# A change to a kernel

A Trainium2 kernel in raw Bass. Each change is traced through the code before it is run; then its result is given, and at the end why.

## The inputs

From the reference program:

~~~python
kernel_name = 'mk_conv_attn_hybrid_d2_conv_nchw384_bd3b13'
~~~

The reference program's inputs, by name, type and shape:

~~~text
x: float32 [8, 384, 32, 32]
L0_conv_norm_w: float32 [384]
L0_conv_in_proj_w: float32 [768, 384]
L0_conv_conv1d_w: float32 [384, 4]
L0_conv_conv1d_b: float32 [384]
L0_conv_x_proj_w: float32 [56, 384]
L0_conv_dt_proj_w: float32 [384, 24]
L0_conv_dt_proj_b: float32 [384]
L0_conv_A_log: float32 [384, 16]
L0_conv_D_param: float32 [384]
L0_conv_out_proj_w: float32 [384, 384]
L0_conv_scale_mod: float32 [1]
L0_conv_dw_w: float32 [384, 3, 3]
L0_conv_dw_b: float32 [384]
L0_conv_res_scale: float32 [1]
L1_attn_Wq: float32 [384, 384]
L1_attn_bq: float32 [384]
L1_attn_Wk: float32 [384, 384]
L1_attn_bk: float32 [384]
L1_attn_Wv: float32 [384, 384]
L1_attn_bv: float32 [384]
L1_attn_Wo: float32 [384, 384]
L1_attn_bo: float32 [384]
L1_ffn_c_fc_1: float32 [1536, 32]
L1_ffn_c_fc_2: float32 [1, 12]
L1_ffn_c_proj_1: float32 [32, 1536]
L1_ffn_c_proj_2: float32 [12, 1]
~~~

## The kernel

This version passes the check below. Parts that the changes do not touch are left out, as marked.

~~~python
from contextlib import ExitStack
import concourse.bass as bass
from concourse import mybir
F32 = mybir.dt.float32
BF16 = mybir.dt.bfloat16
ALU = mybir.AluOpType
ACT = mybir.ActivationFunctionType
AX = mybir.AxisListType.X
NB, C, HH, WW = 8, 384, 32, 32
L = HH * WW
KT = C // 128
HALF = L // 2
NS = 16
NTAP = 4
RANK = 24
NH, DH = 6, 64
QT = L // 128
FF = 1536
NF = FF // 128
KI = 32
WP = WW + 2
UP = L + 2 * (NTAP - 1)
ROWS = 2 * NS * KT
DROWS = NS * KT
VK = KT - 1
NG2 = 2 * NS
NHB = 5
YIN = 16 * 2 * NS
LAG = 2
# ... lines 30 to 41 stand in the diff
ITEMS = (
# ... lines 43 to 54 stand in the diff
def slots():
    total = sum(w for _, _, w in ITEMS)
    out, at = [[] for _ in range(ROWS)], 0.0
    for kind, n, w in ITEMS:
        out[min(ROWS - 1, int(at * ROWS / total))].append((kind, n))
        at += w
# ... lines 61 to 67 stand in the diff
    return [(kind, n) for kind, n in SLOTS[r] if kind in STEP or layer1 and (more or kind not in NEXT)]
def hybrid_block(nc, x, chan, scal, k128, k32, w_in, w_x, w_dt, w_out, wq, wk, wv, wo, fc1, fc2, pr1, pr2, kept, bc_rows, out):
    with ExitStack() as ctx:
        def sb(name, shape, dt=F32):
            return ctx.enter_context(nc.sbuf_tensor(name, shape, dt))
        def sem(name):
            return ctx.enter_context(nc.semaphore(name))
        vec = sb("vec", [128, KT, NV])
        consts = sb("consts", [128, 256])
        ident, ones_c = consts[:, 0:128], consts[:, 128:256]
        ident_bf = sb("ident_bf", [128, 128], BF16)
        causal_bf = sb("causal_bf", [128, 128], BF16)
# ... lines 80 to 82 left out
        w_qp, w_ko, v_w = (sb(n, [128, KT, C]) for n in ("w_qp", "w_ko", "v_w"))
        q_w, op_w = w_qp, w_qp
        k_w, o_w = w_ko, w_ko
        fc_bf = sb("fc_bf", [128, FF], BF16)
        mixed = sb("mixed", [128, C])
        dt_w = [mixed[32:32 + RANK, 0:C], mixed[96:96 + RANK, 0:C]]
        kout_w = mixed[64:64 + KI, 0:C]
# ... lines 90 to 96 stand in the diff
        uc_b = sb("uc_b", [128, KT, L])
        y = sb("y", [128, KT, L])
        zs = sb("zs", [128, KT, L])
        hb = [sb(f"hb{i}", [128, L]) for i in range(NHB)]
        b_row = [sb(f"b_row{i}", [128, L]) for i in range(2)]
        c_row = [sb(f"c_row{i}", [128, L]) for i in range(2)]
        narrow = sb("narrow", [128, L])
# ... lines 104 to 106 left out
        early = du_f[:, 0, 0:256]
        xa = sb("xa", [128, KT, L])
        xn_area = sb("xn_area", [128, KT * L])
        area0 = sb("area0", [128, KT * HH * WP + KT * 2 * WP])
        area1 = sb("area1", [128, KT * UP])
        area2 = sb("area2", [128, KT * L])
        prob = sb("prob", [128, L])
        pt = sb("pt", [128, L])
        xr_a, xr_b, xr_rest = pt[:, 0:HALF].bitcast(BF16), pt[:, HALF:L].bitcast(BF16), prob
        def tiled(area):
            return area[:, 0:KT * L].rearrange("p (k t) -> p k t", k=KT)
        ip_w = xn_area[:, 0:KT * 2 * C].rearrange("p (k e) -> p k e", k=KT)
        xnp = area0[:, :].rearrange("p (k h w) -> p k h w", k=KT, h=HH + 2)
        up = area1[:, :].rearrange("p (k t) -> p k t", k=KT)
        uc_f = tiled(area2)
        xnext, xsq, rstd = tiled(area2), tiled(area1), prob
        gate = du_f
        soft = [[hb[0], hb[1], hb[2]], [tiled(area1)[:, k, :] for k in range(KT)]]
        uc = [uc_f, uc_b]
        du = [du_f, uc_b]
# ... lines 127 to 135 stand in the diff
        bc_raw = [pt[64 * d:64 * d + 32, :] for d in range(2)]
        pS = pW[:, 0:2, :].rearrange("p b t -> p (b t)")
        pT = pW[:, 2:4, :].rearrange("p b t -> p (b t)")
        dt_bank = [pBC[0], pBC[1], pS, pT, pS, pT]
        consts_in, prep_act, prep_dve, prep_pe, prep_pool, fc_split = (
            sem(n) for n in ("consts_in", "prep_act", "prep_dve", "prep_pe", "prep_pool", "fc_split"))
        x_in, xn_in, win_in, out_dma, kept_out, kept_in = (
            sem(n) for n in ("x_in", "xn_in", "win_in", "out_dma", "kept_out", "kept_in"))
# ... lines 144 to 150 left out
        dt_ready, relu_done, sp_abs, sp_exp, sp_ready, delta_ready, du_ready = (
            sem(n) for n in ("dt_ready", "relu_done", "sp_abs", "sp_exp", "sp_ready", "delta_ready", "du_ready"))
        da_ready, m1_done, scan_done, m2_done = (
            sem(n) for n in ("da_ready", "m1_done", "scan_done", "m2_done"))
        y_in = [sem(f"y_in{k}") for k in range(KT)]
        bc_out = [sem(f"bc_out{d}") for d in range(2)]
        b_in = [sem(f"b_in{i}") for i in range(2)]
        c_in = [sem(f"c_in{i}") for i in range(2)]
        q_in, k_in, op_in, o_in = (sem(n) for n in ("q_in", "k_in", "op_in", "o_in"))
# ... lines 160 to 169 stand in the diff
        def at(per, b, n):
            v = b * per + n
# ... lines 172 to 181 stand in the diff
            iteration(0, True, False, True)
            with eng.Fori(1, NB - 1) as b:
                iteration(b, True, True, True)
            iteration(NB - 1, True, True, False)
            iteration(NB, False, True, False)
        def rows():
# ... lines 188 to 192 left out
        def _(sp):
# ... lines 194 to 197 left out
            for dst, src in ((vec[:, :, :], chan.rearrange("(k p) v -> p k v", p=128)),
                             (consts[:, :], k128[:, 0:256]), (early[:, :], k128[:, 256:512]),
                             (small[0:1, 0:2], scal[:, :]),
                             (prob[0:KI, 0:2 * C], k32[:, :]),
                             (small[0:12, 2:3], fc2[:, :]),
                             (small[0:12, 3:4], pr2[:, :]),
                             (xp_w[:, :, :], w_x.rearrange("(k p) e -> p k e", p=128)),
                             (dt_w[0], w_dt[:, :]), (dt_w[1], w_dt[:, :]),
# ... lines 206 to 217 stand in the diff
            def load_rows(b, g):
                d, n, s = g // NS, g % NS, g % 2
                sp.wait_ge(m1_done, at(ROWS, b, KT * (g - 1)))
                if g in (0, NS):
                    sp.wait_ge(bc_out[d], at(16, b, 16))
                sp.dma_start(b_row[s][:, :], bc_rows[d, n:n + 1, :].broadcast_to([128, L])).then_inc(b_in[s], 16)
                sp.wait_ge(m2_done, at(ROWS, b, KT * (g - 1)))
                sp.dma_start(c_row[s][:, :], bc_rows[d, NS + n:NS + n + 1, :].broadcast_to([128, L]))\
# ... lines 226 to 244 stand in the diff
                elif (kind, n) == ("mlp_out", 1):
                    sp.wait_ge(x2_ready, at(2, a, 2))
                    sp.dma_start(out[a].rearrange("(k p) t -> p k t", p=128), xa[:, :, :]).then_inc(out_dma, 16)
            def iteration(b, layer0, layer1, more):
                if layer0:
                    sp.wait_ge(xa_ready, at(6, b, 0))
                    sp.dma_start(xres[:, :, :], x[b].rearrange("(k p) t -> p k t", p=128)).then_inc(x_in, 16)
                    store_rows(b, 0)
                    load_rows(b, 0)
                    load_rows(b, 1)
                    sp.wait_ge(xres_ready, at(3, b, 3))
                    sp.dma_start(kept.rearrange("(k p) t -> p k t", p=128), xres[:, :, :]).then_inc(kept_out, 16)
# ... lines 257 to 262 stand in the diff
                            load_rows(b, g)
                        for r in range(KT * (g - 2), KT * (g - 1)):
                            for kind, n in beside(r, layer1, more):
                                beside_rows(kind, n, b, more)
                    sp.wait_ge(da_ready, at(ROWS, b, ROWS))
                    sp.wait_ge(kept_out, at(16, b, 16))
                    sp.dma_start(xres[:, :, :], kept.rearrange("(k p) t -> p k t", p=128)).then_inc(kept_in, 16)
# ... lines 270 to 276 left out
            sp.wait_ge(out_dma, 16 * NB)
            sp.wait_ge(win_in, 16 * (NB - 1))
            sp.wait_ge(xn_in, 16 * NB)
            sp.wait_ge(x_in, 16 * NB)
            sp.wait_ge(kept_out, 16 * NB)
            sp.wait_ge(kept_in, 16 * NB)
            sp.wait_ge(q_in, 16 * NB)
# ... lines 284 to 290 stand in the diff
            rep = prob[0:12, C:2 * C]
            for k in range(KT):
                pe.matmul(pW[:, 0, k:k + 1], rep[:, 128 * k:128 * k + 128], small[0:12, 2:3], start=True, stop=True)
# ... lines 294 to 300 stand in the diff
                    mm = pe.matmul(bank, w[:, k, cols], src[:, k, toks], start=(k == 0), stop=(k == KT - 1))
                mm.then_inc(done, 1)
            def in_project(b, part):
                if part == 0:
                    pe.wait_ge(xn_ready, at(3, b, 3))
                    pe.wait_ge(rstd_ready, at(1, b, 1))
                    pe.wait_ge(win_in, 16 if isinstance(b, int) else at(16, b, 0))
                else:
                    pe.wait_ge(xa_ready, at(6, b, 0))
                for t in range(6 * part, 6 * part + 6):
# ... lines 311 to 315 left out
                    for k in range(KT):
                        mm = pe.matmul(pW[:, t % 4, :], ip_w[:, k, 128 * m:128 * m + 128],
# ... lines 318 to 320 left out
            def average(bank, src, toks, done):
                for k in range(KT):
                    mm = pe.matmul(bank, ones_c, src[:, k, toks], start=(k == 0), stop=(k == KT - 1))
                mm.then_inc(done, 1)
            def step_size(b, d, k):
                g = KT * d + k
                pe.wait_ge(xd_evac, at(4, b, (1, 1, 2, 4, 4, 4)[g]))
                if g < 2:
                    pe.wait_ge(m2_done, at(ROWS, b, 0))
                if g >= 4:
                    pe.wait_ge(relu_done, at(6, b, g - 1))
                    pe.wait_ge(sp_abs, at(6, b, g - 1))
                for c in range(2):
# ... lines 334 to 369 stand in the diff
                    step_size(b, 1, n)
                elif kind == "ln_mean":
                    for c in range(2):
                        if n == 0:
                            pe.wait_ge(xa_ready, at(6, a, 6))
                            pe.wait_ge(relu_done, at(6, latest(b), 6))
                            pe.wait_ge(sp_abs, at(6, latest(b), 6))
# ... lines 377 to 379 left out
                elif kind == "ln_var":
                    for c in range(2):
                        pe.wait_ge(ln_sq, at(4, a, 2 * n + c + 1))
                        average(pW[:, 2 * c + 1, :], sq_of[n],
                                slice(c * HALF, (c + 1) * HALF), ln_var)
                elif kind == "proj":
                    if n == 0:
                        pe.wait_ge(q_in, at(16, a, 16))
                    elif n == 6:
# ... lines 389 to 397 stand in the diff
                                slice(c * HALF, (c + 1) * HALF), pj_ready)
                    else:
                        j = n - 12
                        for k in range(KT):
# ... lines 402 to 443 stand in the diff
                            slice(c * HALF, (c + 1) * HALF), wo_ready)
                elif kind == "mlp_in":
                    pe.wait_ge(ln_xn, at(2, a, 2))
                    pe.wait_ge(ln_xp, at(2, a, 2))
                    for c in range(2):
                        for k in range(KT):
                            mm = pe.matmul(pW[:, c, :], kin_w[:, k, :],
                                           xn2[:, k, c * HALF:(c + 1) * HALF], start=(k == 0), stop=(k == KT - 1))
                        mm.then_inc(xr_ready, 1)
                elif kind == "mlp":
# ... lines 454 to 456 left out
                    def hidden():
# ... lines 458 to 462 left out
                        for f in range(FGRP):
# ... lines 464 to 466 left out
                            mm = pe.matmul(pW[:, f, :], fc_bf[0:2 * KI, 128 * ft:128 * ft + 128],
# ... lines 468 to 471 left out
                    if q >= 1:
# ... lines 473 to 475 left out
                        for f in range(FGRP):
                            ft = FGRP * (q - 1) + f
                            mm = pe.matmul(pW[0:KI, 3, :], pr_w[:, ft, :], hid[:, (g - 1) % 2, f, :],
                                           start=(ft == 0), stop=(ft == NF - 1))
                        mm.then_inc(r_done, 1)
                elif kind == "mlp_out":
                    pe.wait_ge(r_evac, at(2, a, n + 1))
                    for m in range(KT):
                        mm = pe.matmul(pW[:, m, :], kout_w[:, 128 * m:128 * m + 128],
# ... lines 485 to 492 left out
            def iteration(b, layer0, layer1, more):
                if layer0:
# ... lines 495 to 499 left out
                    for d in range(2):
                        pe.wait_ge(uc_ready, at(6, b, 3 * d + 3))
                        for c in range(2):
                            for k in range(KT):
                                mm = pe.matmul(pW[0:56, 2 * d + c, :], xp_w[:, k, :],
# ... lines 505 to 533 left out
        def _(act):
# ... lines 535 to 567 left out
            def tap(b, j):
# ... lines 569 to 576 left out
                dst = gate[:, VK, :] if j == 0 else hb[j % 2][:, :]
                act.activation(dst.rearrange("p (h w) -> p h w", w=WW), win, ACT.Identity,
                               bias=vec[:, VK, V_DWB:V_DWB + 1] if j == 0 else 0.0,
# ... lines 580 to 589 left out
            def item(kind, n, b, early):
# ... lines 591 to 593 left out
                elif kind == "step_in" and not early:
# ... lines 595 to 597 left out
                    act.activation(delta[1][:, n, :], dt_bank[KT + n][:, :], ACT.Relu,
                                   bias=vec[:, n, V_DTB:V_DTB + 1]).then_inc(relu_done, 1)
# ... lines 600 to 609 left out
                elif kind == "ln_scale" and early:
# ... lines 611 to 613 left out
                    for c in range(2):
                        act.wait_ge(ln_var, at(4, a, 2 * n + c + 1))
                        act.activation(prob[:, c * HALF:(c + 1) * HALF], pW[:, 2 * c + 1, :], ACT.Ln,
                                       bias=eps5).then_inc(ln_log, 1)
                    for c in range(2):
                        act.wait_ge(ln_log, at(4, a, 2 * n + c + 1))
                        act.activation(prob[:, c * HALF:(c + 1) * HALF], prob[:, c * HALF:(c + 1) * HALF], ACT.Exp,
                                       scale=-0.5).then_inc(ln_rs, 1)
# ... lines 622 to 628 stand in the diff
                        if n >= 6:
                            act.wait_ge(delta_ready, at(6, latest(b), 6))
                        if n < 6:
                            ev = act.activation(qT[:, m, toks], bank, ACT.Identity, bias=bq_s[:, m:m + 1], scale=0.125)
# ... lines 633 to 671 stand in the diff
                    g = c * NFG + q
                    if q < NFG:
                        act.wait_ge(fc_ready, at(2 * NFG, a, g + 1))
                        if g >= 2:
                            act.wait_ge(r_done, at(2 * NFG, a, g - 1))
                        act.activation(hid[:, g % 2, :, :], pW[:, 0:FGRP, :], ACT.Gelu).then_inc(h_ready, 1)
                    else:
                        act.wait_ge(r_done, at(2 * NFG, a, g))
                        act.copy(rr[:, c * HALF:(c + 1) * HALF], pW[0:KI, 3, :]).then_inc(r_evac, 1)
                elif kind == "next_square" and early:
                    act.wait_ge(xn_in, at(16, b + 1, 16))
                    act.wait_ge(xr_ready, at(2, b, 0))
                    act.wait_ge(cv_step, at(24, b + 1, 0))
                    for k in range(KT):
# ... lines 686 to 692 stand in the diff
            def iteration(b, layer0, layer1, more):
                if layer0:
                    if isinstance(b, int) and b == 0:
# ... lines 696 to 705 left out
                    for d in range(2):
                        for k in range(KT):
                            act.wait_ge(cv_step, at(24, b, 12 * d + 9 + k + 1))
                            act.activation(uc[d][:, k, :], uc[d][:, k, :], ACT.Silu,
                                           bias=vec[:, k, V_CB:V_CB + 1]).then_inc(uc_ready, 1)
# ... lines 711 to 742 left out
        def _(dve):
# ... lines 744 to 757 left out
            dve.tensor_scalar(vec[:, :, V_A:V_A + NS], vec[:, :, V_A:V_A + NS], -1.0, None, ALU.mult)
            dve.tensor_scalar(bq_s, vec[:, :, V_BQ], 0.125, None, ALU.mult)
            dve.wait_ge(prep_pe, 1)
            for k in range(KT):
                dve.tensor_scalar(kin_w[:, k, :].rearrange("p (q i) -> p q i", q=4),
# ... lines 763 to 768 stand in the diff
            dve.tensor_tensor(g_col, small[:, 8:9], small[:, 9:10], ALU.mult).then_inc(prep_dve, 1)
            dve.wait_ge(prep_dve, 2)
            def relu(b, k):
                dve.wait_ge(sp_abs, at(6, b, k + 1))
                dve.wait_ge(da_ready, at(ROWS, b, 0))
                dve.tensor_scalar(delta[0][:, k, :], dt_bank[k][:, :], vec[:, k, V_DTB:V_DTB + 1], 0.0,
                                  ALU.add, ALU.max).then_inc(relu_done, 1)
# ... lines 776 to 835 left out
            def scan_row(b, r, n, k, d):
# ... lines 837 to 839 left out
                dve.tensor_tensor_scan(flow(d, buf), flow(d, buf), flow(d, hb[r % NHB][:, :]), 0.0,
                                       ALU.mult, ALU.add).then_inc(scan_done, 1)
            def output_row(b, r, n, k, d):
                g = NS * d + n
                if k == 0:
                    dve.wait_ge(c_in[g % 2], at(16 * NS, b, 16 * (g // 2 + 1)))
# ... lines 846 to 851 stand in the diff
                    soft_sum(b, 1, n)
                    times_u(b, 1, n)
                elif kind == "ln_mean" and not early:
                    for c in range(2):
                        toks = slice(c * HALF, (c + 1) * HALF)
                        if n == 0:
                            dve.wait_ge(ip_ready, at(12, latest(b), 12))
                        dve.wait_ge(ln_mean, at(4, a, 2 * n + c + 1))
                        dve.tensor_tensor(lnx_of[n][:, :, toks], xa[:, :, toks],
                                          pW[:, 2 * c:2 * c + 1, :].broadcast_to([128, KT, HALF]),
                                          ALU.subtract).then_inc(ln_xc, 1)
                elif kind == "ln_scale" and not early:
                    toks = slice(0, HALF)
                    dve.wait_ge(ln_rs, at(4, a, 2 * n + 1))
# ... lines 866 to 892 stand in the diff
                    dve.wait_ge(wo_ready, at(6, a, n + 1))
                    dve.scalar_tensor_tensor(out=xa[:, m, toks], in0=pW[:, n % 4, :], scalar=vec[:, m, V_BO:V_BO + 1],
                                             in1=xa[:, m, toks], op0=ALU.add, op1=ALU.add).then_inc(wo_add, 1)
                elif kind == "mlp_in" and not early:
                    dve.wait_ge(xr_step, at(5, a, 1))
                    dve.tensor_tensor(xr_rest[:, :], pS, xr_a, ALU.subtract).then_inc(xr_step, 1)
# ... lines 899 to 965 left out
                        item(kind, i, b, False)
            samples(dve, iteration)
        @block.gpsimd
# ... lines 969 to 978 stand in the diff
                                       prob[:, toks].unsqueeze(1).broadcast_to([128, KT, HALF]), ALU.mult)\
                        .then_inc(ln_xp, 1)
            def input_row(b, r, n, k, d):
# ... lines 982 to 1040 left out
def kernel(**inputs):
# ... lines 1042 to 1045 left out
    at = {n[8:]: np.asarray(v) for n, v in inputs.items() if n.startswith("L1_attn_")}
# ... lines 1047 to 1067 left out
    for name, a in arrays.items():
        a = np.ascontiguousarray(a)
        feed[f"in_{name}"] = a
        args.append(nc.dram_tensor(f"in_{name}", a.shape, mybir.dt.from_np(a.dtype), kind="ExternalInput").ap())
# ... lines 1072 to 1077 left out
~~~

## The check

Each version is built for the chip and then run in the instruction-level simulator with its race detector on. The run must end, and the outputs must be finite and agree with the reference within bounds. A version can fail by a data race, a semaphore race, a deadlock, NaN or inf, wrong values, a read of memory that it has not written, or a refusal by the build. The simulator fills memory that was never written with NaN and refuses most reads of bytes that still belong to an earlier tile. The race detector takes semaphore waits and drains, with what follows from them, as order. Queue order serves between TensorE's matmuls and transposes, except in the row-tile case below; on another engine it does not order a compute instruction's write after an earlier compute instruction's read, whatever the distance. It also counts as data races, when nothing orders them, two engines on one PSUM bank and 32-partition quadrant, reads included; two matmuls from different row tiles of one tiling mode into one bank and quadrant; and two Pool instructions in which different Q7 cores both read or both write the same 16 partitions, the cores being counted from each operand's start partition. A wait on an engine's compute instruction covers its earlier compute instructions. Most reads of SBUF or PSUM bytes last written under another tensor's name are refused, padding included.

## Change 1, to the kernel above

~~~diff
--- before.py
+++ after.py
@@ -30,12 +30,41 @@
 (V_NW, V_CB, V_DTB, V_D, V_DWB, V_BQ, V_BK, V_BV, V_BO) = range(9)
 V_CW, V_DW, V_A = 9, 13, 22
 NV = V_A + NS
-GROUPS = []
-for _h in range(0, NH, 2):
-    for _g in (_h, _h + 1):
-        GROUPS += [[(_g, QT - 1, 0)]] + [[(_g, i, 0), (_g, QT - 2 - i, 128 * (i + 1))] for i in range(QT // 2 - 1)]
-    GROUPS.append([(_h, QT // 2 - 1, 0), (_h + 1, QT // 2 - 1, HALF)])
-NG = len(GROUPS)
+SFILL = [
+    [(3, 0, 512)], [(1, 0, 256), (5, 512, 256)], [(2, 0, 256), (6, 512, 256)],
+    [(0, 0, 128), (2, 256, 128), (4, 512, 128), (6, 768, 128)],
+    [(4, 0, 512)], [(5, 0, 512)], [(6, 0, 512)], [(7, 0, 512)], [(7, 512, 512)],
+]
+SLOT = [(12, 1), (4, 17), (8, 17), (0, 9), (16, 1), (20, 1), (24, 1), (28, 1), (29, 1)]
+TFILL = [
+    [(0, 0, 512)], [(1, 128, 384), (3, 384, 128)], [(0, 512, 512)], [(2, 256, 256), (6, 768, 256)],
+    [(1, 512, 512)], [(2, 512, 512)], [(3, 512, 512)], [(4, 512, 512)], [(5, 640, 384), (7, 896, 128)],
+]
+NQ = len(SFILL)
+NF9 = NH * NQ
+AHEAD, BEHIND, NPB = NQ + 1, 2, 3
+STEPS = [[("S", 2 * i), ("S", 2 * i + 1)] for i in range(AHEAD // 2)]
+STEPS[-1].append(("M", 0))
+for _g in range(NF9):
+    _step = [("T", _g)]
+    if _g + AHEAD < NF9:
+        _step.append(("S", _g + AHEAD))
+    if _g % NQ == NQ - 1 and _g + 1 < NF9:
+        _step.append(("M", _g // NQ + 1))
+    if _g >= BEHIND:
+        _step.append(("V", _g - BEHIND))
+    STEPS.append(_step)
+STEPS.append([("V", _g) for _g in range(NF9 - BEHIND, NF9)])
+NSTEP = len(STEPS)
+VW = 3 * DH * KT
+LEAD = AHEAD // 2
+TILES = [op for step in STEPS for op in step if op[0] != "V"]
+TILE_AT = {op: t for t, op in enumerate(TILES)}
+DONE_AT = {}
+for _s, _step in enumerate(STEPS):
+    for _kind, _g in _step:
+        if _kind == "V" and _g % NQ in (3, NQ - 1):
+            DONE_AT.setdefault(min(_s + 1, NSTEP - 1), []).append((_g // NQ, int(_g % NQ == NQ - 1), _g))
 NPJ = 20
 FGRP = 3
 NFG = NF // FGRP
@@ -43,12 +72,12 @@
     [("step_bc", 0, 0.5)] + [("step_in", k, 0.5) for k in range(KT)]
     + [("step_log", 0, 1.0)] + [("step_sum", k, 0.4) for k in range(KT)]
     + [("ln_mean", 0, 0.8), ("ln_var", 0, 0.9), ("ln_scale", 0, 0.765)]
-    + [("proj", t, (0.75, 0.75, 0.75, 0.75)[t // 6]) for t in range(NPJ)]
-    + [x for p in range(NG + 1) for x in (("scores", p, 0.9), ("values", p, 0.9))]
-    + [("ctx_t", g, 0.4) for g in range(6)]
+    + [("proj", t, 0.75) for t in range(12)]
+    + [x for i in range(4) for x in (("proj", 12 + 2 * i, 0.6), ("proj", 13 + 2 * i, 0.6), ("att", i, 0.6))]
+    + [("att", i, 0.6 if i < LEAD else 0.95) for i in range(4, NSTEP)]
     + [("wo", t, 0.75) for t in range(6)]
     + [("ln_mean", 1, 0.8), ("ln_var", 1, 0.9), ("ln_scale", 1, 0.9), ("mlp_in", 0, 1.395)]
-    + [x for c in range(2) for x in [("mlp", c * (NFG + 1) + q, 1.6 if q < NFG else 1.6) for q in range(NFG + 1)]
+    + [x for c in range(2) for x in [("mlp", c * (NFG + 1) + q, 1.3) for q in range(NFG + 1)]
        + [("mlp_out", c, 0.7)]]
     + [("next_square", 0, 0.8), ("next_mean", 0, 1.0), ("next_norm", 0, 1.0)]
 )
@@ -61,7 +90,6 @@
     return out
 SLOTS = slots()
 NEXT = ("next_square", "next_mean", "next_norm")
-CROWDED = [n for n in range(1, NG + 1) if any({("values", n - 1), ("scores", n)} <= set(row) for row in SLOTS)]
 STEP = ("step_bc", "step_in", "step_log", "step_sum")
 ALONE = [(kind, n) for kind, n, _ in ITEMS if kind not in NEXT + STEP]
 def beside(r, layer1, more):
@@ -90,7 +118,10 @@
         pr_w = sb("pr_w", [128, NF, KI])
         kin_w = sb("kin_w", [128, KT, 4 * KI])
         small = sb("small", [128, 64])
-        stat = sb("stat", [128, 3, 4])
+        peak = sb("peak", [128, 2, QT, 4])
+        nm, nm_rest = (sb(n, [128, QT]) for n in ("nm", "nm_rest"))
+        nm_parts = sb("nm_parts", [128, QT, 3], BF16)
+        one_bf = sb("one_bf", [4, 1], BF16)
         xres = sb("xres", [128, KT, L])
         delta = [sb("delta", [128, KT, L]), xres]
         du_f = sb("du_f", [128, KT, L])
@@ -127,9 +158,17 @@
         xn1, xn2 = tiled(xn_area), tiled(area1)
         sq_of = [tiled(area0), tiled(area2)]
         lnx_of = [xn1, xn2]
-        qT, kT, ctxT = tiled(area0), tiled(area1), tiled(area0)
-        vtok = area2[:, :].rearrange("p (j c) -> p j c", j=QT)
-        ctxk = xn_area[:, :].rearrange("p (j c) -> p j c", j=QT)
+        qT, kT, ctxT = tiled(area0), tiled(area1), tiled(xn_area)
+        w_spare = w_qp[:, :, :].rearrange("p k c -> p (k c)")
+        vpair = [area2[:, VW * j:VW * j + VW] for j in range(5)]            + [w_spare[:, VW * j:VW * j + VW] for j in range(2)] + [narrow[:, 0:VW]]
+        v_ones = [t.rearrange("p (j m c) -> p j m c", m=KT, c=3 * DH)[:, :, :, DH:2 * DH]
+                  for t in (area2[:, 0:5 * VW], w_spare, narrow[:, 0:VW])]
+        shift = [area0[:, KT * L:KT * L + HALF // 2].bitcast(BF16), narrow[:, VW:VW + HALF // 2].bitcast(BF16)]
+        expT = [prob[:, 0:HALF], prob[:, HALF:L], pt[:, 0:HALF]]
+        rinv = [pt[DH * i:DH * i + DH, HALF:L] for i in range(2)]
+        def values_of(h, j):
+            v0 = 3 * DH * (h // 2) + DH * (h % 2)
+            return vpair[j][:, v0:v0 + 2 * DH]
         hid = area0[:, 0:2 * FGRP * HALF].rearrange("p (s f t) -> p s f t", s=2, f=FGRP)
         pBC = [ctx.enter_context(nc.psum_tensor(f"pBC{i}", [128, L], F32)) for i in range(2)]
         pW = ctx.enter_context(nc.psum_tensor("pW", [128, 4, HALF], F32))
@@ -160,10 +199,11 @@
         yz_ready, op_ready, xa_ready = (sem(n) for n in ("yz_ready", "op_ready", "xa_ready"))
         ln_mean, ln_xc, ln_sq, ln_var, ln_log, ln_rs, ln_xn, ln_xp = (
             sem(n) for n in ("ln_mean", "ln_xc", "ln_sq", "ln_var", "ln_log", "ln_rs", "ln_xn", "ln_xp"))
-        pj_ready, pj_evac, s_ready, nmax_ready, p_ready, tr_ready, pt_ready, pv_done, rinv_ready, ctx_ready = (
-            sem(n) for n in ("pj_ready", "pj_evac", "s_ready", "nmax_ready", "p_ready", "tr_ready", "pt_ready",
-                             "pv_done", "rinv_ready", "ctx_ready"))
-        ct_ready, ct_evac, wo_ready, wo_add = (sem(n) for n in ("ct_ready", "ct_evac", "wo_ready", "wo_add"))
+        pj_ready, pj_evac, s_ready, s_read, nm_step, m_ready, m_evac, t_ready, exp_ready, pv_done = (
+            sem(n) for n in ("pj_ready", "pj_evac", "s_ready", "s_read", "nm_step", "m_ready", "m_evac", "t_ready",
+                             "exp_ready", "pv_done"))
+        rinv_ready, ctx_ready, wo_ready, wo_add, v_one = (
+            sem(n) for n in ("rinv_ready", "ctx_ready", "wo_ready", "wo_add", "v_one"))
         xr_ready, xr_step, fc_ready, h_ready, r_done, r_evac, fo_ready, x2_ready = (
             sem(n) for n in ("xr_ready", "xr_step", "fc_ready", "h_ready", "r_done", "r_evac", "fo_ready",
                              "x2_ready"))
@@ -172,10 +212,14 @@
             return max(v, 0) if isinstance(v, int) else v
         def alone(b):
             return isinstance(b, int) and b == NB
-        def scores_bank(b, n):
-            return pBC[0] if alone(b) and n % 2 else pS
-        def prob_bank(b, half):
-            return pBC[1][:, half * HALF:(half + 1) * HALF] if alone(b) else pW[:, 2 + half, :]
+        def tile_banks(b):
+            rows = [pW[:, 0, :], pW[:, 1, :]]
+            return rows + [t[:, c * HALF:(c + 1) * HALF] for t in pBC for c in range(2)] if alone(b) else rows
+        def tile_bank(b, op):
+            banks = tile_banks(b)
+            return banks[TILE_AT[op] % len(banks)]
+        def proj_bank(n):
+            return pW[:, n % 4 if n < 12 else 2 + n % 2, :]
         def latest(b):
             return min(b, NB - 1) if isinstance(b, int) else b
         def samples(eng, iteration):
@@ -206,12 +250,12 @@
                              (v_w[:, :, :], wv.rearrange("(k p) e -> p k e", p=128)),
                              (fc_raw[0:KI, :], fc1[:, :]), (fc_raw[KI:2 * KI, :], fc1[:, :]),
                              (fc_raw[2 * KI:3 * KI, :], fc1[:, :]), (fc_raw[3 * KI:4 * KI, :], fc1[:, :]),
-                             (pr_w[:, :, :], pr1.rearrange("(f p) i -> p f i", p=128))):
+                             (pr_w[:, :, :], pr1.rearrange("(f p) i -> p f i", p=128)),
+                             (o_w[:, :, :], wo.rearrange("(k p) e -> p k e", p=128))):
                 sp.dma_start(dst, src).then_inc(consts_in, 16)
             def load_weight(dst, src, landed):
                 sp.dma_start(dst[:, :, :], src.rearrange("(k p) e -> p k e", p=128)).then_inc(landed, 16)
             load_weight(op_w, w_out, op_in)
-            load_weight(k_w, wk, k_in)
             def store_rows(b, d):
                 sp.wait_ge(xd_evac, at(4, b, 2 * d + 2))
                 sp.dma_start(bc_rows[d], bc_raw[d]).then_inc(bc_out[d], 16)
@@ -226,19 +270,17 @@
                   .then_inc(c_in[s], 16)
             def beside_rows(kind, n, b, more):
                 a = b - 1
-                if (kind, n) == ("proj", 5):
-                    sp.wait_ge(pj_ready, at(NPJ, a, 6))
-                    if not alone(b):
-                        load_weight(op_w, w_out, op_in)
-                elif (kind, n) == ("proj", 11):
+                if (kind, n) == ("proj", 11):
                     sp.wait_ge(pj_ready, at(NPJ, a, 12))
                     load_weight(o_w, wo, o_in)
-                elif (kind, n) == ("ctx_t", 5) and more:
-                    sp.wait_ge(ct_evac, at(6, a, 6))
-                    sp.dma_start(ip_w, w_in.rearrange("(k p) e -> p k e", p=128)).then_inc(win_in, 16)
+                elif (kind, n) == ("wo", 0) and not alone(b):
+                    sp.wait_ge(pv_done, at(NF9, a, NF9))
+                    load_weight(op_w, w_out, op_in)
                 elif (kind, n) == ("wo", 5) and not alone(b):
                     sp.wait_ge(wo_ready, at(6, a, 6))
                     load_weight(k_w, wk, k_in)
+                    if more:
+                        sp.dma_start(ip_w, w_in.rearrange("(k p) e -> p k e", p=128)).then_inc(win_in, 16)
                 elif (kind, n) == ("ln_var", 1) and more:
                     sp.wait_ge(ln_var, at(4, a, 4))
                     load_next(b + 1)
@@ -257,6 +299,8 @@
                     if more and not layer1:
                         sp.wait_ge(du_ready, at(6, b, 3))
                         load_next(b + 1)
+                        sp.wait_ge(prep_pe, 1)
+                        load_weight(k_w, wk, k_in)
                     store_rows(b, 1)
                     for g in range(2, NG2 + 2):
                         if g < NG2:
@@ -284,7 +328,7 @@
             sp.wait_ge(k_in, 16 * NB)
             sp.wait_ge(op_in, 16 * NB)
             sp.wait_ge(o_in, 16 * NB)
-        NCONST = 16 * 16
+        NCONST = 16 * 17
         @block.tensor
         def _(pe):
             pe.wait_ge(consts_in, NCONST)
@@ -294,7 +338,12 @@
             pe.matmul(pW[0:KI, 1, 0:C], small[0:12, 3:4].broadcast_to([12, KI]), rep, start=True, stop=True)
             pe.wait_ge(prep_pool, 1)
             pe.matmul(pW[:, 2, 0:2], small[0:1, 32:33].broadcast_to([1, 128]), small[0:1, 0:2],
-                      start=True, stop=True).then_inc(prep_pe, 1)
+                      start=True, stop=True)
+            for m in range(KT):
+                for k in range(KT):
+                    mm = pe.matmul(pW[:, 3, m:m + 1], o_w[:, k, 128 * m:128 * m + 128], vec[:, k, V_BV:V_BV + 1],
+                                   start=(k == 0), stop=(k == KT - 1))
+            mm.then_inc(prep_pe, 1)
             pe.wait_ge(prep_dve, 1)
             def project(bank, w, cols, src, toks, done):
                 for k in range(KT):
@@ -334,36 +383,71 @@
                     mm = pe.matmul(dt_bank[g][:, c * HALF:(c + 1) * HALF], dt_w[d][:, 128 * k:128 * k + 128],
                                    dtr[d][:, c * HALF:(c + 1) * HALF], start=True, stop=True)
                 mm.then_inc(dt_ready, 1)
+            def bank_free(b, op):
+                a, t = b - 1, TILE_AT[op] - len(tile_banks(b))
+                if t < 0:
+                    pe.wait_ge(pj_evac, at(NPJ, a, 12))
+                    if alone(b):
+                        pe.wait_ge(m2_done, at(ROWS, a, ROWS))
+                else:
+                    kind, n = TILES[t]
+                    if kind == "S":
+                        pe.wait_ge(s_read, at(NF9, a, n + 1))
+                    elif kind == "M":
+                        pe.wait_ge(m_evac, at(NH, a, n + 1))
+                    else:
+                        pe.wait_ge(exp_ready, at(NF9, a, n + 1))
             def scores(b, n):
-                a, bank = b - 1, scores_bank(b, n)
-                pe.wait_ge(pj_evac, at(NPJ, a, NPJ))
-                if alone(b):
-                    pe.wait_ge(m2_done, at(ROWS, a, ROWS))
-                    if n >= 2:
-                        pe.wait_ge(p_ready, at(NG, a, n - 1))
-                elif n:
-                    pe.wait_ge(p_ready, at(NG, a, n))
-                for h, i, c0 in GROUPS[n]:
-                    p0, end = DH * (h % 2), c0 + 128 * (i + 1)
-                    q = qT[p0:p0 + DH, h // 2, 128 * i:128 * i + 128]
-                    for lo, hi in ((c0, min(end, HALF)), (max(c0, HALF), end)):
-                        if lo < hi:
-                            pe.matmul(bank[:, lo:hi], q, kT[p0:p0 + DH, h // 2, lo - c0:hi - c0],
-                                      start=True, stop=hi != end)
-                    mm = pe.matmul(bank[:, end - 128:end], ident_bf[:, :], causal_bf[:, :], start=False, stop=True)
+                h, bank, at0 = n // NQ, tile_bank(b, ("S", n)), 0
+                p0 = DH * (h % 2)
+                bank_free(b, ("S", n))
+                for i, k0, w in SFILL[n % NQ]:
+                    diagonal = k0 + w == 128 * (i + 1)
+                    mm = pe.matmul(bank[:, at0:at0 + w], qT[p0:p0 + DH, h // 2, 128 * i:128 * i + 128],
+                                   kT[p0:p0 + DH, h // 2, k0:k0 + w], start=True, stop=not diagonal)
+                    at0 += w
+                    if diagonal:
+                        mm = pe.matmul(bank[:, at0 - 128:at0], ident_bf[:, :], causal_bf[:, :], start=False, stop=True)
                 mm.then_inc(s_ready, 1)
-            def transpose_prob(b, g):
-                a = b - 1
-                pe.wait_ge(p_ready, at(NG, a, g + 1))
-                for half in range(2):
-                    if g:
-                        pe.wait_ge(pt_ready, at(2 * NG, a, 2 * g - 1 + half))
-                    if g and half and not alone(b):
-                        pe.wait_ge(ctx_ready, at(NG, a, g))
-                    for j in range(4):
-                        mm = pe.transpose(prob_bank(b, half)[:, 128 * j:128 * j + 128],
-                                          prob[:, half * HALF + 128 * j:half * HALF + 128 * j + 128], ident)
-                    mm.then_inc(tr_ready, 1)
+            def maxima(b, h):
+                bank = tile_bank(b, ("M", h))
+                bank_free(b, ("M", h))
+                pe.wait_ge(nm_step, at(5 * NH, b - 1, 5 * h + 5))
+                for i in range(QT):
+                    c, j = i // 4, i % 4
+                    mm = pe.matmul(bank[32 * c:32 * c + 3, 128 * j:128 * j + 128], nm_parts[:, i, :], ident_bf[:, :],
+                                   start=True, stop=True)
+                mm.then_inc(m_ready, 1)
+            def scores_t(b, g):
+                h, bank, at0 = g // NQ, tile_bank(b, ("T", g)), 0
+                p0 = DH * (h % 2)
+                bank_free(b, ("T", g))
+                pe.wait_ge(m_evac, at(NH, b - 1, h + 1))
+                for j, t0, w in TFILL[g % NQ]:
+                    c, diagonal, out_t = t0 // HALF, t0 == 128 * j, bank[:, at0:at0 + w]
+                    pe.matmul(out_t, kT[p0:p0 + DH, h // 2, 128 * j:128 * j + 128],
+                              qT[p0:p0 + DH, h // 2, t0:t0 + w], start=True, stop=False)
+                    if diagonal:
+                        pe.matmul(out_t[:, 0:128], causal_bf[:, :], ident_bf[:, :], start=False, stop=False)
+                    mm = pe.matmul(out_t, one_bf[0:3, :].broadcast_to([3, 128]),
+                                   shift[c][0:3, t0 - c * HALF:t0 - c * HALF + w], start=False, stop=True)
+                    at0 += w
+                mm.then_inc(t_ready, 1)
+            def values(b, g):
+                a, h, q, at0 = b - 1, g // NQ, g % NQ, 0
+                pe.wait_ge(exp_ready, at(NF9, a, g + 1))
+                if g == 0:
+                    pe.wait_ge(pj_evac, at(NPJ, a, NPJ))
+                    pe.wait_ge(v_one, at(1, a, 1))
+                if h and q in (0, 2):
+                    pe.wait_ge(ctx_ready, at(2 * NH, a, 2 * h - 1 + q // 2))
+                for j, t0, w in TFILL[q]:
+                    c = t0 // HALF
+                    last = (q, j) in ((3, 2), (NQ - 1, 7))
+                    mm = pe.matmul(pW[:, 2 + c, t0 - c * HALF:t0 - c * HALF + w], values_of(h, j),
+                                   expT[g % NPB][:, at0:at0 + w], start=(j == 0), stop=last)
+                    at0 += w
+                mm.then_inc(pv_done, 1)
             def item(kind, n, b):
                 a = b - 1
                 if kind == "step_in":
@@ -389,9 +473,11 @@
                         pe.wait_ge(k_in, at(16, a, 16))
                     pe.wait_ge(ln_xn, at(2, a, 1))
                     pe.wait_ge(ln_xp, at(2, a, 1))
-                    if n >= 4:
+                    if n >= 12:
+                        pe.wait_ge(pj_evac, at(NPJ, a, n - 1))
+                    elif n >= 4:
                         pe.wait_ge(pj_evac, at(NPJ, a, n - 3))
-                    bank = pW[:, n % 4, :]
+                    bank = proj_bank(n)
                     if n < 12:
                         m, c = n % 6 // 2, n % 2
                         project(bank, (q_w, k_w)[n // 6], slice(128 * m, 128 * m + 128), xn1,
@@ -402,42 +488,21 @@
                             mm = pe.matmul(bank[:, 0:C], xn1[:, k, 128 * j:128 * j + 128], v_w[:, k, :],
                                            start=(k == 0), stop=(k == KT - 1))
                         mm.then_inc(pj_ready, 1)
-                elif kind == "scores" and alone(b):
-                    if n:
-                        transpose_prob(b, n - 1)
-                    for m in ((0, 1) if n == 0 else (n + 1,)):
-                        if m < NG:
-                            scores(b, m)
-                elif kind == "scores":
-                    if n < NG:
-                        scores(b, n)
-                    if n:
-                        transpose_prob(b, n - 1)
-                elif kind == "values":
-                    if n:
-                        g = n - 1
-                        pe.wait_ge(pt_ready, at(2 * NG, a, 2 * g + 2))
-                        if alone(b):
-                            pe.wait_ge(ctx_ready, at(NG, a, g))
-                        for t, (h, i, c0) in enumerate(GROUPS[g]):
-                            for j in range(i + 1):
-                                mm = pe.matmul(pW[:, 3, DH * t:DH * t + DH], pt[:, c0 + 128 * j:c0 + 128 * j + 128],
-                                               vtok[:, j, DH * h:DH * h + DH], start=(j == 0), stop=(j == i))
-                        mm.then_inc(pv_done, 1)
-                elif kind == "ctx_t":
-                    m, c = n // 2, n % 2
-                    pe.wait_ge(ctx_ready, at(NG, a, NG))
-                    if n >= 4:
-                        pe.wait_ge(ct_evac, at(6, a, n - 3))
-                    for j in range(4):
-                        mm = pe.transpose(pW[:, n % 4, 128 * j:128 * j + 128],
-                                          ctxk[:, 4 * c + j, 128 * m:128 * m + 128], ident)
-                    mm.then_inc(ct_ready, 1)
+                elif kind == "att":
+                    for what, i in STEPS[n]:
+                        if what == "S":
+                            scores(b, i)
+                        elif what == "M":
+                            maxima(b, i)
+                        elif what == "T":
+                            scores_t(b, i)
+                        else:
+                            values(b, i)
                 elif kind == "wo":
                     m, c = n // 2, n % 2
                     if n == 0:
                         pe.wait_ge(o_in, at(16, a, 16))
-                    pe.wait_ge(ct_evac, at(6, a, 6))
+                    pe.wait_ge(ctx_ready, at(2 * NH, a, 2 * NH))
                     if n >= 4:
                         pe.wait_ge(wo_add, at(6, a, n - 3))
                     project(pW[:, n % 4, :], o_w, slice(128 * m, 128 * m + 128), ctxT,
@@ -622,7 +687,7 @@
                 elif kind == "proj" and not early:
                     act.wait_ge(pj_ready, at(NPJ, a, n + 1))
                     act.wait_ge(ln_var, at(4, a, 2))
-                    bank = pW[:, n % 4, :]
+                    bank = proj_bank(n)
                     if n < 12:
                         m, c = n % 6 // 2, n % 2
                         toks = slice(c * HALF, (c + 1) * HALF)
@@ -633,39 +698,29 @@
                         else:
                             ev = act.activation(kT[:, m, toks], bank, ACT.Identity, bias=vec[:, m, V_BK:V_BK + 1])
                     else:
-                        ev = act.copy(vtok[:, n - 12, :], bank[:, 0:C])
+                        heads = vpair[n - 12].rearrange("p (m c) -> p m c", m=KT)
+                        act.copy(heads[:, :, 0:DH], bank[:, 0:C].rearrange("p (m c) -> p m c", m=KT)[:, :, 0:DH])
+                        ev = act.copy(heads[:, :, 2 * DH:3 * DH],
+                                      bank[:, 0:C].rearrange("p (m c) -> p m c", m=KT)[:, :, DH:2 * DH])
                     ev.then_inc(pj_evac, 1)
-                elif kind == "values" and early:
-                    if n:
-                        g = n - 1
-                        for half in range(2):
-                            act.wait_ge(tr_ready, at(2 * NG, a, 2 * g + half + 1))
-                            if g:
-                                act.wait_ge(pv_done, at(NG, a, g))
-                            act.copy(pt[:, half * HALF:(half + 1) * HALF], prob_bank(b, half)).then_inc(pt_ready, 1)
-                    if n < NG:
-                        act.wait_ge(nmax_ready, at(NG, a, n + 1))
-                        if n:
-                            act.wait_ge(tr_ready, at(2 * NG, a, 2 * n))
-                        else:
-                            act.wait_ge(ln_xn, at(2, a, 1))
-                            act.wait_ge(ln_xp, at(2, a, 1))
-                        if n >= 2:
-                            act.wait_ge(ctx_ready, at(NG, a, n - 1))
-                        for t, (h, i, c0) in enumerate(GROUPS[n]):
-                            st = 2 * (n % 2) + t
-                            end = c0 + 128 * (i + 1)
-                            ex = act.activation(prob[:, c0:end], scores_bank(b, n)[:, c0:end], ACT.Exp, bias=stat[:, 0, st:st + 1],
-                                                accum_out=stat[:, 1, st:st + 1])
-                        ex.then_inc(p_ready, 1)
-                elif kind == "ctx_t" and not early:
-                    m, c = n // 2, n % 2
-                    act.wait_ge(ct_ready, at(6, a, n + 1))
-                    act.activation(ctxT[:, m, c * HALF:(c + 1) * HALF], pW[:, n % 4, :], ACT.Identity,
-                                   bias=vec[:, m, V_BV:V_BV + 1]).then_inc(ct_evac, 1)
+                elif kind == "att" and not early:
+                    for what, i in STEPS[n]:
+                        if what == "M":
+                            act.wait_ge(m_ready, at(NH, a, i + 1))
+                            act.copy(shift[0][0:3, :], tile_bank(b, ("M", i))[0:3, :])
+                            act.copy(shift[1][0:3, :], tile_bank(b, ("M", i))[32:35, :]).then_inc(m_evac, 1)
+                        elif what == "T":
+                            act.wait_ge(t_ready, at(NF9, a, i + 1))
+                            if i == 0:
+                                act.wait_ge(ln_xn, at(2, a, 1))
+                                act.wait_ge(ln_xp, at(2, a, 1))
+                            if i >= NPB:
+                                act.wait_ge(pv_done, at(NF9, a, i - NPB + 1))
+                            act.activation(expT[i % NPB], tile_bank(b, ("T", i)), ACT.Exp).then_inc(exp_ready, 1)
                 elif kind == "mlp_in" and not early:
                     act.wait_ge(xr_ready, at(2, a, 2))
-                    act.wait_ge(pv_done, at(NG, a, NG))
+                    act.wait_ge(pv_done, at(NF9, a, NF9))
+                    act.wait_ge(ctx_ready, at(2 * NH, a, 2 * NH))
                     act.copy(xr_a, pS).then_inc(xr_step, 1)
                 elif kind == "mlp" and not early:
                     c, q = n // (NFG + 1), n % (NFG + 1)
@@ -686,7 +741,7 @@
                         act.activation(xsq[:, k, :], xnext[:, k, :], ACT.Square).then_inc(sq_ready, 1)
                 elif kind == "next_mean" and not early:
                     act.wait_ge(ms_ready, at(2, b + 1, 2))
-                    act.wait_ge(tr_ready, at(2 * NG, b, 0))
+                    act.wait_ge(pv_done, at(NF9, b, 0))
                     act.activation(rstd[:, :], pS, ACT.Ln, bias=eps6).then_inc(ms_log, 1)
                     act.wait_ge(ms_log, at(1, b + 1, 1))
                     act.activation(rstd[:, :], rstd[:, :], ACT.Exp, scale=-0.5).then_inc(rstd_ready, 1)
@@ -763,6 +818,7 @@
                                   early[:, 160 + KI * k:192 + KI * k].unsqueeze(1).broadcast_to([128, 4, KI]),
                                   pW[:, 0, k:k + 1], None, ALU.mult)
             dve.tensor_tensor(kout_w, prob[0:KI, 0:C], pW[0:KI, 1, 0:C], ALU.mult)
+            dve.tensor_tensor(vec[:, :, V_BO], vec[:, :, V_BO], pW[:, 3, 0:KT], ALU.add)
             dve.tensor_copy(small[:, 8:10], pW[:, 2, 0:2]).then_inc(prep_dve, 1)
             dve.wait_ge(prep_dve, 1)
             dve.tensor_copy(rs_col, small[:, 9:10])
@@ -846,6 +902,36 @@
                 dve.wait_ge(scan_done, at(ROWS, b, r + 1))
                 dve.tensor_tensor(hb[r % NHB][:, :], pBC[r % 2][:, :], c_row[g % 2][:, :], ALU.mult)\
                    .then_inc(m2_done, 1)
+            def row_max(b, n):
+                (s0, ds), w = SLOT[n % NQ], SFILL[n % NQ][0][2]
+                np_ = HALF // w
+                dve.wait_ge(s_ready, at(NF9, b - 1, n + 1))
+                dst = peak[:, n // NQ % 2, :, :].rearrange("p i s -> p (i s)")[:, s0:s0 + ds * (np_ - 1) + 1:ds]
+                dve.tensor_reduce(dst, tile_bank(b, ("S", n)).rearrange("p (a w) -> p a w", w=w), AX, ALU.max,
+                                  negate=True).then_inc(s_read, 1)
+            def split_max(b, h):
+                a = b - 1
+                dve.wait_ge(s_read, at(NF9, a, NQ * (h + 1)))
+                dve.tensor_reduce(nm[:, :], peak[:, h % 2, :, :], AX, ALU.min).then_inc(nm_step, 1)
+                dve.wait_ge(nm_step, at(5 * NH, a, 5 * h + 1))
+                if h:
+                    dve.wait_ge(m_ready, at(NH, a, h))
+                dve.tensor_copy(nm_parts[:, :, 0], nm[:, :]).then_inc(nm_step, 1)
+                dve.wait_ge(nm_step, at(5 * NH, a, 5 * h + 2))
+                dve.tensor_tensor(nm_rest[:, :], nm[:, :], nm_parts[:, :, 0], ALU.subtract).then_inc(nm_step, 1)
+                dve.wait_ge(nm_step, at(5 * NH, a, 5 * h + 3))
+                dve.tensor_copy(nm_parts[:, :, 1], nm_rest[:, :]).then_inc(nm_step, 1)
+                dve.wait_ge(nm_step, at(5 * NH, a, 5 * h + 4))
+                dve.tensor_tensor(nm_parts[:, :, 2], nm_rest[:, :], nm_parts[:, :, 1], ALU.subtract)\
+                   .then_inc(nm_step, 1)
+            def normalise(b, h, c, g):
+                a, p0 = b - 1, DH * (h % 2)
+                dve.wait_ge(pv_done, at(NF9, a, g + 1))
+                dve.wait_ge(ctx_ready, at(2 * NH, a, 2 * h + c))
+                dve.reciprocal(rinv[h % 2], pW[DH - p0:2 * DH - p0, 2 + c, :]).then_inc(rinv_ready, 1)
+                dve.wait_ge(rinv_ready, at(2 * NH, a, 2 * h + c + 1))
+                dve.tensor_tensor(ctxT[p0:p0 + DH, h // 2, c * HALF:(c + 1) * HALF], pW[p0:p0 + DH, 2 + c, :], rinv[h % 2],
+                                  ALU.mult).then_inc(ctx_ready, 1)
             def item(kind, n, b, early):
                 a = b - 1
                 if kind == "step_sum" and not early:
@@ -866,27 +952,16 @@
                     dve.tensor_tensor(lnx_of[n][:, :, toks], lnx_of[n][:, :, toks],
                                       prob[:, toks].unsqueeze(1).broadcast_to([128, KT, HALF]), ALU.mult)\
                        .then_inc(ln_xn, 1)
-                elif kind == "values" and early and n < NG:
-                    dve.wait_ge(s_ready, at(NG, a, n + 1))
-                    if n >= 2:
-                        dve.wait_ge(p_ready, at(NG, a, n - 1))
-                    for t, (h, i, c0) in enumerate(GROUPS[n]):
-                        st = 2 * (n % 2) + t
-                        mx = dve.tensor_reduce(stat[:, 0, st:st + 1], scores_bank(b, n)[:, c0:c0 + 128 * (i + 1)], AX, ALU.max,
-                                               negate=True)
-                    mx.then_inc(nmax_ready, 1)
-                elif (kind == "scores" and early == (n not in CROWDED) and n >= 2
-                      or kind == "values" and not early and n == NG):
-                    g = n - 2 if kind == "scores" else n - 1
-                    st, nt = 2 * (g % 2), len(GROUPS[g])
-                    dve.wait_ge(p_ready, at(NG, a, g + 1))
-                    dve.reciprocal(stat[:, 2, st:st + nt], stat[:, 1, st:st + nt]).then_inc(rinv_ready, 1)
-                    dve.wait_ge(rinv_ready, at(NG, a, g + 1))
-                    dve.wait_ge(pv_done, at(NG, a, g + 1))
-                    for t, (h, i, c0) in enumerate(GROUPS[g]):
-                        cx = dve.tensor_scalar(ctxk[:, i, DH * h:DH * h + DH], pW[:, 3, DH * t:DH * t + DH],
-                                               stat[:, 2, st + t:st + t + 1], None, ALU.mult)
-                    cx.then_inc(ctx_ready, 1)
+                elif kind == "att" and early:
+                    for what, i in STEPS[n]:
+                        if what == "S":
+                            row_max(b, i)
+                elif kind == "att":
+                    for what, i in STEPS[n]:
+                        if what == "S" and i % NQ == NQ - 1:
+                            split_max(b, i // NQ)
+                    for h, c, g in DONE_AT.get(n, ()):
+                        normalise(b, h, c, g)
                 elif kind == "wo" and not early:
                     m, c = n // 2, n % 2
                     toks = slice(c * HALF, (c + 1) * HALF)
@@ -969,10 +1044,17 @@
         def _(pool):
             pool.memset(small[0:1, 32:33], 1.0).then_inc(prep_pool, 1)
             pool.memset(narrow[:, :], 0.0).then_inc(prep_pool, 1)
-            pool.memset(stat[:, :, :], 0.0).then_inc(prep_pool, 1)
+            pool.memset(peak[:, :, :, :], 3.0e38)
+            pool.memset(one_bf[:, :], 1.0).then_inc(prep_pool, 1)
             def item(kind, n, b):
                 a = b - 1
-                if kind == "ln_scale":
+                if kind == "proj" and n == 8:
+                    pool.wait_ge(pj_ready, at(NPJ, a, 6))
+                    pool.wait_ge(relu_done, at(6, latest(b), 6))
+                    for t in v_ones:
+                        ms = pool.memset(t, 1.0)
+                    ms.then_inc(v_one, 1)
+                elif kind == "ln_scale":
                     toks = slice(HALF, L)
                     pool.wait_ge(ln_rs, at(4, a, 2 * n + 2))
                     pool.tensor_tensor(lnx_of[n][:, :, toks], lnx_of[n][:, :, toks],
~~~

### Trace

1. The hunks in order.
- Tables `SFILL`, `SLOT`, `TFILL`, `STEPS`, `TILES`, `DONE_AT` replace `GROUPS`: NQ=9, NF9=54, AHEAD=10, LEAD=5, NSTEP=60, VW=576.
- `ITEMS`: "att" replaces scores, values, ctx_t; att 0..2 sit between proj 12..19, att 3 right after.
- New SBUF: `peak`, `nm`, `nm_rest`, `nm_parts`, `one_bf`.
- New views: `ctxT` in `xn_area`; `vpair` in `area2`, `w_qp`, `narrow`; `shift` in `area0`, `narrow`; `expT` in `prob`, `pt`; `rinv` in `pt`.
- New semaphores; `tile_bank`, `proj_bank`.
- SP: `o_w` joins the constants, `NCONST = 16 * 17`; the loads of `k_w`, `op_w`, `ip_w` move.
- PE: bias matmuls into `pW[:, 3]`; `bank_free`, `scores`, `maxima`, `scores_t`, `values`.
- ACT: V copies, shift copies, Exp.
- DVE: `V_BO` add, `row_max`, `split_max`, `normalise`.
- Pool: memsets of `peak`, `one_bf`, `v_ones`.

2. Counts. The constant list prints 16 loads before the change and 17 after. `k_in`: one load in iteration 0 (`more and not layer1`), seven at ("wo", 5) for b=1..7, total 8. `op_in`: one at the start, seven at ("wo", 0), total 8. `win_in`: `more` holds for b=1..6, as before. All agree with the final waits. The first `k_w` load overwrites `w_ko` behind `sp.wait_ge(prep_pe, 1)`, which the last bias matmul raises.

3. Slots. Weights: step items 4.2, LN 2.465, proj 9, interleave 7.2, att 0.6+55×0.95=52.85, wo 4.5, second LN and mlp_in 3.995, mlp 14.4, next 2.8; total 101.41, 0.9467 rows per unit. An att of weight 0.95 spans 0.90 row, so some rows hold two att items. att4 starts at 22.865 (row 21), att5 at 23.465 (row 22), att6 at 24.415 (row 23), att7 at 25.365 (row 24.01), att8 at 26.315 (row 24.91). Rows shared later: steps 17/18, 27/28, 37/38, 47/48, 57/58.

4. Does a shared row deadlock? DVE runs the early parts (`row_max`) before the late parts. A cycle needs `row_max` of the second step to depend on a late part of the first. `split_max(h)` falls in the step of S(9h+8): steps 4, 12, 21, 30, 39, 48; M(h) is at 4, 13, 22, 31, 40, 49. Step 4 is alone in row 21 among att items after att3 (22.265, row 21.08): att3 and att4 share it. Early: `row_max` S6..S9. PE issues S6..S9 before M0, each `bank_free` waiting on `s_read` two tiles back. Then `split_max(0)` gives `nm_step` 5 and M0 runs. Pair 47/48: M5 is in step 49, another row. `normalise` sits at steps 9h+11 and 9h+16; `values` needing it (q=0: step 9h+16 for the next head; q=2: 9h+18). In step 9h+16 PE issues V last, after S, so `row_max` of that step precedes it. A pair starting at such a step would be fatal if it had an S: steps 16, 25, 34, 43, 52 start no pair. The row loops themselves are left out. No cycle found.

5. Zero regions in `scores_t`. Fill 1: (1,128,384) opens with `start=True`, adds mask and shift; then (3,384,128) starts at columns 384:512 after the first group is closed. Groups are sequential, so clearing bits harms nothing. In `values`, `start=(j == 0)` occurs at q=0 (bank 2) and q=2 (bank 3), each covering 512 columns; later keys accumulate. Bank 2 gets keys 0,1,3,2; bank 3 gets 0,2,6,1,2..: q=3 holds (2,256,256) for c=0 and (6,768,256) for c=1, so bank 3 gets 0,6,1,2,3,4,5,7. Coverage is complete.

6. `peak` slots. Fill 3: s0=0, step 9 gives 0, 9, 18, 27, tiles 0, 2, 4, 6. Fill 1: 4, 21; fill 2: 8, 25; rest 12, 16, 20, 24, 28, 29. Each index lies in its tile's four; unused ones hold 3.0e38 and lose the min. `shift[0]` occupies `area0` columns 3072:3328 of 3468; `shift[1]` is `narrow` 576:832.

7. Row tiles in `scores_t`. The Trainium skill, "PSUM — Partial Sum Buffer", states that two TensorE writes from different row tiles of one tiling mode into one bank and quadrant collide. For odd h the score matmul has K=64 at partition 64; the shift matmul `one_bf[0:3, :]` has K=3 at partition 0; the mask has K=128. These are three tile sizes, 64, 32 and 128 rows, so three tiling modes, and the check counts only one mode. Across heads the reuse of a bank goes through `bank_free`. In `maxima` K=128 with column tiles 0 and 32: no row conflict.

8. Banks 0 and 1 against projections. S0 has t<0 and waits `pj_evac` 12; proj 12..19 use banks 2 and 3 with `pj_evac >= n - 1`. For n=12 that is 11, covering proj 10 in bank 2; n=13 waits 12, covering proj 11 in bank 3. V0 waits `pj_evac` 20. `wo` 0 waits `ctx_ready` 12, which follows `pv_done` 54, `exp_ready` 54 and so every tile read. These close.

9. Shift overwrite. ACT's M(h+1) copy writes `shift` after `m_ready >= h+2`; M(h+1) follows T(9h+8) on PE, and a wait covers earlier matmuls. T of head h+1 waits `m_evac`. Closed by `m_ready`.

10. `peak` and `nm` on DVE. `row_max` for S of head h+2 writes `peak[h % 2]`, read by `split_max(h)`. S(9h+18) is in step g=9h+8, after T(9h+8), which waited `m_evac >= h+1`, following `nm_step` 5h+5. Ordered through `s_ready`. `split_max(h+1)` writes `nm` after `s_read >= 9h+18`; S(9h+17) follows T(9h+7), same chain. `rinv` is guarded by `ctx_ready >= 2h+c`. `rinv` starts at the same partition as the `ctxT` slice, and one input only is PSUM.

11. V and ones. Pool's memset at proj 8 waits `pj_ready` 6 (reads of `q_w`, and through `ln_var` the end of `area2` use by LN is not needed: n=0 squares into `area0`) and `relu_done` 6 (reads of `dtr`). ACT writes disjoint columns 0:64 and 128:192. `area2` also held `uc_f` and `xnext`; `ln_mean` waits chain behind `ip_ready` 12 and `relu_done` 6, which follow them. Does anything later need `narrow` as zero, from `pool.memset(narrow[:, :], 0.0)`? Its views (lines 104 to 106) are left out. V and shift now overwrite columns 0:832 on all partitions each sample; `rr` and `dtr` are rewritten before use where printed.

12. `op_w` timing. Its load now lands after `pv_done` 54, at ("wo", 0): unit 75.7, row 71, before the end-of-scan out-projection. `ip_w` loads after `wo_ready` 6, the last read of `ctxT`. `xn2` lives in `area1`. Pool's consecutive memsets all start at partition 0, so each core keeps its own.

13. Values. Stale columns do not reach Exp: every `TFILL` and `SFILL` fill sums to 512. The transposed mask uses `causal_bf` as the stationary operand. The `V_BV` bias folds into `V_BO` through `o_w`. `qT` carries 0.125 in both passes.

14. Weighing. No printed line shows a certain fault. The riskiest new access is the shift matmul into the bank of an odd head's K=64 matmul, closed only by its different tile size, then the `v_ones` memset, closed by `pool.wait_ge(pj_ready, at(NPJ, a, 6))` and `relu_done`. A race remains the likeliest failure among many aliases; the forecast is a pass.

Verdict before the run: it passes the check (chance of passing: 57 in 100).

### Result

The version passed the check.

## Why change 1 passed

A near version failed with a data race:

~~~text
RaceCondition: Single-core race (core 0)
WRITE(pt) without proper synchronization with prior op READ(pt) which is DVE instruction #3193, but this WRITE is only synchronized with DVE instructions through #3192.
Prior Instruction I-10925 : DVE TensorTensor wait:S[rinv_ready]>=95 out=[dt.float32@xn_area_set+198656:[[3072, 64], [1, 512]]] in=[dt.float32@pW_set+132096:[[2048, 64], [1, 512]], dt.float32@pt_set+66048:[[1024, 64], [1, 512]]] op=AluOpType.mult  update:S[ctx_ready]++1
Current Instruction I-10927 : DVE Reciprocal wait:S[pv_done]>=432 out=[dt.float32@pt_set+66048:[[1024, 64], [1, 512]]] in=[dt.float32@pW_set+1536:[[2048, 64], [1, 512]]]  update:S[rinv_ready]++1
~~~

From that version to this one:

~~~diff
--- before.py
+++ after.py
@@ -928,4 +928,5 @@
                 a, p0 = b - 1, DH * (h % 2)
                 dve.wait_ge(pv_done, at(NF9, a, g + 1))
+                dve.wait_ge(ctx_ready, at(2 * NH, a, 2 * h + c))
                 dve.reciprocal(rinv[h % 2], pW[DH - p0:2 * DH - p0, 2 + c, :]).then_inc(rinv_ready, 1)
                 dve.wait_ge(rinv_ready, at(2 * NH, a, 2 * h + c + 1))
~~~

The weak place is `rinv[h % 2]`, which both halves of a head share: `normalise(b, h, 1, g)` writes it with `dve.reciprocal` after the multiply of `normalise(b, h, 0, g)` read it. The check's stated rule decides: off TensorE, queue order does not order a write after an earlier read. `dve.wait_ge(ctx_ready, at(2 * NH, a, 2 * h + c))` supplies the order, because the earlier multiply raises `ctx_ready`.

The near version lacks that line, and the message names the pair. `rinv_ready>=95` is 7×12+11, so a=7, h=5, c=0 (I-10925). `pv_done>=432` is 7×54+54, so h=5, c=1 (I-10927). Both touch `pt_set+66048`, which is 64×1024+512, that is `rinv[1]`. `pv_done` gives no order: `values` last waits on `ctx_ready` at 2h, for q=2, and the reader raises 2h+1.

The race shows only there because other DVE self-waits usually cover it. For heads 0 to 4 a `split_max` (steps 12, 21, 30, 39, 48) waits on `nm_step` between the two halves. Head 5 normalises at steps 56 and 59 with none between. In earlier samples the `scan_done` wait of `output_row` likely covers it; the `alone` iteration has no scan.

The Trainium skill, "VectorE: DVE Perf Modes", measures same-engine read-after-write only. Harm from this write-after-read on a chip is not run.

The trace in hindsight. Step 10 decided it: "`rinv` is guarded by `ctx_ready >= 2h+c`", though step 14 did not rank it.

- Step 3, "27/28, 37/38, 47/48, 57/58": step 27 lands at 41.998, so the pairs are 26/27, 36/37, 46/47, 56/57. Step 4's "Pair 47/48" falls with it.
- Step 4, "steps 9h+11 and 9h+16": for h=5 the second is 59, by `min(_s + 1, NSTEP - 1)`.
- Step 4, "would be fatal": the V in step 9h+16 waits for `ctx_ready` 2h+1, raised in step 9h+11.
- Step 11, "columns 0:832 on all partitions": only 0:576 are written on all partitions; ACT's copy into `shift[1][0:3, :]` writes 576:832 on partitions 0 to 2 alone.

Steps 4 and 11 rested on left-out lines (row loops, views of `narrow`), step 7 on a guess at tiling modes. The pass settles these for the simulator only.

To carry over. When a change adds a scratch buffer that one engine other than TensorE writes, reads and rewrites, find the wait that orders each rewrite after the last read. Test it in the last trips, where unrelated waits on that engine no longer fall between the two.
